# A change to a kernel

A Trainium2 kernel in raw Bass. Each change is traced through the code before it is run; then its result is given, and at the end why.

## The inputs

The reference program's inputs, by name, type and shape:

~~~text
L0_attn_x: float32 [2, 2048, 128]
L0_attn_wq: float32 [128, 1024]
L0_attn_wk_down: float32 [128, 64]
L0_attn_wv_down: float32 [128, 64]
L0_attn_wk_up: float32 [32, 128]
L0_attn_wv_up: float32 [32, 128]
L0_attn_wo: float32 [1024, 128]
L0_ffn_w1_w: float32 [512, 128]
L0_ffn_w1_s: float32 [512]
L0_ffn_w2_w: float32 [512, 128]
L0_ffn_w2_s: float32 [512]
L0_ffn_h1_w: float32 [512, 512]
L0_ffn_h1_s: float32 [512]
L0_ffn_h2_w: float32 [512, 512]
L0_ffn_h2_s: float32 [512]
L0_ffn_w3_w: float32 [128, 512]
L0_ffn_w3_s: float32 [128]
~~~

## The kernel

This version passes the check below. Parts that the changes do not touch are left out, as marked.

~~~python
import numpy as np
import concourse.bass as bass
from concourse import mybir
from contextlib import ExitStack
F32 = mybir.dt.float32
F32R = mybir.dt.float32r
BF16 = mybir.dt.bfloat16
F16 = mybir.dt.float16
ALU = mybir.AluOpType
ACT = mybir.ActivationFunctionType
AX = mybir.AxisListType
ds = bass.ds
P = 128
BATCH, SEQ, DM = 2, 2048, 128
TOK = BATCH * SEQ
HEADS, KV, HD, LAT = 8, 2, 128, 32
REP = HEADS // KV
HID = 512
FFN_W, FFN_COLS = {}, 0
for _name, _in, _out in (("w1", DM, HID), ("w2", DM, HID), ("h1", HID, HID), ("h2", HID, HID), ("w3", HID, DM)):
    FFN_W[_name] = (FFN_COLS, _in // 128, _out)
    FFN_COLS += _in // 128 * _out
EPS = 1e-5
GT = 512
TPG = GT // P
GROUPS = TOK // GT
QG = SEQ // GT
KT = SEQ // P
VW = LAT + 1
VPARTS = 3
# ... lines 31 to 36 left out
class Chain:
    def __init__(self, eng, sem, base=0):
        self.eng, self.sem, self.base, self.n = eng, sem, base, 0
    def __call__(self, ins):
# ... lines 41 to 47 stand in the diff
    with ExitStack() as keep:
        sb = lambda name, shape, dt: keep.enter_context(nc.sbuf_tensor(name, shape, dt))
        W = {}
        W["ident"] = sb("ident", [P, P], F32)
        W["identb"] = sb("identb", [P, P], BF16)
# ... lines 53 to 68 stand in the diff
        sem = lambda name: ctx.enter_context(nc.semaphore(name))
        psum = lambda name, shape: ctx.enter_context(nc.psum_tensor(name, shape, F32))
# ... lines 71 to 73 left out
        wvu_pad = sb("wvu_pad", [P, REP, REP, LAT], F32)
# ... lines 75 to 81 stand in the diff
        rstd = [sb(f"rstd{u}", [P, TPG], F32) for u in range(2)]
        xn = [sb(f"xn{u}", [P, TPG, DM], F32) for u in range(2)]
# ... lines 84 to 91 left out
        held = sb("held", [P, 1], F32)
# ... lines 93 to 96 left out
        psA = psum("psA", [P, KV, P])
        psW = psum("psW", [P, KV, P])
# ... lines 99 to 105 stand in the diff
        t_ready = sem("t_ready")
# ... lines 107 to 110 left out
        hi_ready = sem("hi_ready")
        lo_ready = sem("lo_ready")
        v_ready = sem("v_ready")
        vf_ready = sem("vf_ready")
        stored = [sem(f"stored{u}") for u in range(2)]
# ... lines 116 to 127 stand in the diff
                sp.dma_start(wvd_sb[:, :], wvd).then_inc(w_loaded, 16)
                sp.dma_start(wo_sb[:, :, :], wo.rearrange("(h d) m -> d h m", d=HD)).then_inc(w_loaded, 16)
# ... lines 130 to 139 stand in the diff
                    for u in range(2):
                        tok = ds(sp.snap((2 * i + u) * GT), GT)
                        tiles = ds(sp.snap((2 * i + u) * TPG), TPG)
                        sp.wait_ge(lo_ready, 3 * (2 * i + u + 2))
                        for c in range(KV):
                            sp.dma_start(q_dram[1, c * P:(c + 1) * P, tok], ql[u][:, c, :].bitcast(F32))\
                              .then_inc(stored[u], 16)
                            sp.dma_start(q_dram[0, c * P:(c + 1) * P, tok], qh[u][:, c, :].bitcast(F32))\
                              .then_inc(stored[u], 16)
                        sp.dma_start(k_dram[0, :, tok], kh[u][:, :].bitcast(F32)).then_inc(stored[u], 16)
                        sp.dma_start(k_dram[1, :, tok], kl[u][:, :].bitcast(F32)).then_inc(stored[u], 16)
                        sp.wait_ge(v_ready, 2 * i + u + 1)
# ... lines 152 to 164 stand in the diff
                pool.affine_select(out=W["ident"][:, :], in_=W["ident"][:, :], compare_op=ALU.not_equal, fill=1.0,
                                   base=0, pattern=[[-1, P]], channel_multiplier=1).then_inc(p1, 1)
                pool.wait_ge(p1, 2)
                pool.tensor_copy(W["identb"][:, :], W["ident"][:, :]).then_inc(consts, 1)
                def rstd_of(j, u):
                    pool.wait_ge(mv_ready, j + 1)
                    pool.tensor_tensor(ve[u][:, :], mv[u][:, :, 1], W["eps"][:, :], ALU.add).then_inc(p1, 1)
                    pool.wait_ge(p1, 2 + j + 1)
                    pool.tensor_tensor(rstd[u][:, :], ve[u][:, :], W["mhalf"][:, :], ALU.pow).then_inc(rstd_ready, 1)
                rstd_of(0, 0)
                with pool.Fori(0, GROUPS // 2) as i:
                    for u in range(2):
# ... lines 177 to 180 left out
                        part = [vp[u][:, :, :, VW * n:VW * n + LAT] for n in range(VPARTS)]
# ... lines 182 to 188 left out
            def _(act):
# ... lines 190 to 193 left out
                act.activation(W["wo_eff"][:, :, :], psW[:, :, :], ACT.Copy).then_inc(w_ready, 1)
                with act.Fori(0, GROUPS // 2) as i:
                    for u in range(2):
# ... lines 197 to 204 stand in the diff
                        for c in range(KV):
                            act.wait_ge(proj_ready, 4 * j + 2 + c)
                            act.activation(qh[u][:, c, :], psQ[c][:, :], ACT.Copy).then_inc(hi_ready, 1)
# ... lines 208 to 211 left out
            def _(dve):
# ... lines 213 to 217 left out
                dve.wait_ge(d1, 4)
# ... lines 219 to 228 stand in the diff
                    for t in range(TPG):
                        last = dve.bn_aggr(mv[u][:, t, :], bst[u][:, t, :])
                    last.then_inc(mv_ready, 1)
                def normalise(j, u):
# ... lines 233 to 241 stand in the diff
                    for u in range(2):
# ... lines 243 to 253 left out
            def _(pe):
# ... lines 255 to 288 left out
NP_BUF = 5
# ... lines 290 to 296 stand in the diff
        self.tiles, at = [], 0
        for kt in (first, first + 1):
# ... lines 299 to 302 left out
        self.first = first == 0
        self.last = first + 2 == TPG * (self.g + 1)
PAIRS = [Pair(job, first) for job in range(JOBS) for first in range(0, TPG * (job % QG + 1), 2)]
STEPS = len(PAIRS)
# ... lines 307 to 321 left out
def rest_columns(k):
    width = PAIRS[k % STEPS].width
    cut = int(width * POOL_SHARE) // 64 * 64
    return slice(0, cut), slice(cut, width)
def ended(p):
# ... lines 327 to 333 stand in the diff
        psum = lambda name, shape: ctx.enter_context(nc.psum_tensor(name, shape, F32))
        qs = [sb(f"qs{e}", [P, SEQ], F32R) for e in range(BATCH)]
        ks = [sb(f"ks{e}", [P, SEQ], F32R) for e in range(BATCH)]
# ... lines 337 to 354 left out
        v_loaded = [sem(f"v_loaded{e}") for e in range(BATCH)]
# ... lines 356 to 362 stand in the diff
        nmax_ready = sem("nmax_ready")
# ... lines 364 to 393 left out
        with nc.Block() as block:
            @block.sync
            def _(sp):
                def load_qk(h, e):
# ... lines 398 to 401 left out
                    for n, part in enumerate((0, 1, 0)):
                        sp.dma_start(ks[e][n * LAT:(n + 1) * LAT, :].bitcast(F32),
                                     k_dram[part, ds(h // REP * LAT, LAT), tok]).then_inc(qk_loaded[e], 16)
# ... lines 405 to 415 stand in the diff
                        sp.wait_ge(pv_done, FREE_P + h * STEPS + STEPS // BATCH * (e + 1))
                        load_v(h + 1, e)
            @block.gpsimd
            def _(pool):
# ... lines 420 to 429 left out
                def body(h, last):
                    for p in range(STEPS):
                        k = pair_at(p + LAG, last)
                        if k is not None:
                            take_rest(pool, k, h * STEPS + k, rest_columns(k)[0], rest_pool)
# ... lines 435 to 441 stand in the diff
            @block.scalar
            def _(act):
                act.sem_inc(exp_done, FREE_ST)
# ... lines 445 to 456 left out
                def body(h, last):
                    for p in range(STEPS + 1):
                        if p < STEPS and (k := pair_at(p + LAG, last)) is not None:
                            exponentials(k, h * STEPS + k)
                        for job, number in turns(p, h, last):
                            mrow(job, number)
                        if (job := ended(p)) is not None:
                            act.wait_ge(pv_done, FREE_P + h * STEPS + p + 1)
# ... lines 465 to 471 stand in the diff
                    mrow(job, job)
# ... lines 473 to 476 left out
            def _(dve):
# ... lines 478 to 517 left out
                def body(h, last):
                    for p in range(STEPS + 1):
                        for n in share(p, last):
                            maximum(n, h)
                        if p < STEPS:
                            k = pair_at(p + LAG - 1, last)
                            if k is not None:
# ... lines 525 to 530 stand in the diff
                    take_rest(dve, k, k, rest_columns(k)[1], rest_dve)
                heads(body)(dve)
            @block.tensor
            def _(pe):
                pe.sem_inc(pv_done, FREE_P)
                def scores_q(n, h):
# ... lines 537 to 542 left out
                    bank = s_max[n % 2]
# ... lines 544 to 597 left out
                def body(h, last):
                    turned = len(PRE_TURNS) + h * JOBS
                    for p in range(STEPS + 1):
                        chunks = share(p, last)
                        if chunks:
                            scores_q(chunks[0], h)
                        if p < STEPS and (k := pair_at(p + LAG, last)) is not None:
                            scores_k(k, h * STEPS + k, h)
                        for n in chunks[1:]:
                            scores_q(n, h)
                        if (job := ended(p - 1)) is not None:
                            turn_sums(job, h * JOBS + job, turned)
                        for _, number in turns(p, h, last):
                            turn_maxima(number, h * JOBS + ended_before(p))
                            turned = turned + 1
                        if p < STEPS:
                            multiply(p, h)
# ... lines 615 to 619 left out
                        turn_maxima(CHUNKS[n - TURN][0], 0)
# ... lines 621 to 634 stand in the diff
        mv = {n: sb(f"f_mv_{n}", [P, TPG, 2], F32) for n in "abo"}
# ... lines 636 to 658 stand in the diff
        rs = {n: sem(f"rstd_{n}") for n in "abo"}
        pc = {n: sem(f"pool_{n}") for n in "abo"}
# ... lines 661 to 672 stand in the diff
                    body(i, 2 * i + u, u)
# ... lines 674 to 735 stand in the diff
                            act.wait_ge(prod_done, MT * j + m - 1)
                        act.activation(sg[m % 2][:, :], ring[2 * m % 4][:, :], ACT.Silu, scale=W["s1"][:, m:m + 1])\
                           .then_inc(silu_done, 1)
# ... lines 739 to 833 stand in the diff
                                             start=(c == 0), stop=(c == KV - 1))
                    last.then_inc(ao_ready, 1)
                def n_turn(j):
                    pe.wait_ge(xn_ready, j + 1)
# ... lines 838 to 892 stand in the diff
    import concourse.bacc as bacc
# ... lines 894 to 905 stand in the diff
    aps = {n: nc.dram_tensor("in_" + n, a.shape, F32, kind="ExternalInput").ap() for n, a in ins.items()}
# ... lines 907 to 910 left out
~~~

## The check

Each version is built for the chip and then run in the instruction-level simulator with its race detector on. The run must end, and the outputs must be finite and agree with the reference within bounds. A version can fail by a data race, a semaphore race, a deadlock, NaN or inf, wrong values, a read of memory that it has not written, or a refusal by the build. The simulator fills memory that was never written with NaN and refuses most reads of bytes that still belong to an earlier tile. The race detector takes semaphore waits and drains, with what follows from them, as order. Queue order serves between TensorE's matmuls and transposes, except in the row-tile case below; on another engine it does not order a compute instruction's write after an earlier compute instruction's read, whatever the distance. It also counts as data races, when nothing orders them, two engines on one PSUM bank and 32-partition quadrant, reads included; two matmuls from different row tiles of one tiling mode into one bank and quadrant; and two Pool instructions in which different Q7 cores both read or both write the same 16 partitions, the cores being counted from each operand's start partition. A wait on an engine's compute instruction covers its earlier compute instructions. Most reads of SBUF or PSUM bytes last written under another tensor's name are refused, padding included.

## Change 1, to the kernel above

~~~diff
--- before.py
+++ after.py
@@ -41,7 +41,7 @@
         self.n += 1
         ins.then_inc(self.sem, 1)
         self.eng.wait_ge(self.sem, self.base + self.n)
-def layer(nc, x, wqT, wkd, wvd, wkuT, wvuT, wo, w1T, w2T, h1T, h2T, w3T, s1, s2, sh1, sh2, s3, out):
+def layer(nc, x, wqT, wkd, wvd, wkuT, wvuT, wo, ffn_w, s1, s2, sh1, sh2, s3, out):
     q_dram = nc.dram_tensor("q_parts", [2, HEADS * LAT, TOK], F32, kind="Internal").ap()
     k_dram = nc.dram_tensor("k_parts", [2, KV * LAT, TOK], F32, kind="Internal").ap()
     v_dram = nc.dram_tensor("v_parts", [P, KV, TOK // P, VC], BF16, kind="Internal").ap()
@@ -53,16 +53,20 @@
         W["mhalf"] = sb("mhalf", [P, TPG], F32)
         W["eps"] = sb("eps", [P, TPG], F32)
         W["wo_eff"] = sb("wo_eff", [P, KV, DM], F32)
-        for n, dt in (("raw", F32), ("hi", F32R), ("lo", F32R)):
-            W["w_" + n] = sb("ffn_w_" + n, [P, FFN_COLS], dt)
+        W["w_hi"] = sb("ffn_w_hi", [P, FFN_COLS], F32R)
+        W["w_lo"] = sb("ffn_w_lo", [P, FFN_COLS], F32R)
+        W["w_raw"] = sb("ffn_w_raw", [P, FFN_COLS // HEADS], F32)
+        W["w_cut"] = sb("ffn_w_cut", [P, FFN_COLS // HEADS], F32)
+        W["ones"] = sb("ones", [P, 1], F32)
+        W["x"] = sb("x_all", [P, TOK // P, DM], F32)
         W["s1"], W["s2"], W["sh1"], W["sh2"] = (sb("scale_" + n, [P, 4], F32) for n in ("w1", "w2", "h1", "h2"))
         W["s3"] = sb("scale_w3", [P, 1], F32)
         W["y"] = sb("y_lat", [P, BATCH * KT, HEADS * LAT], F32)
-        prepare(nc, W, x, wqT, wkd, wvd, wkuT, wvuT, wo, w1T, w2T, h1T, h2T, w3T, s1, s2, sh1, sh2, s3,
+        prepare(nc, W, x, wqT, wkd, wvd, wkuT, wvuT, wo, ffn_w, s1, s2, sh1, sh2, s3,
                 q_dram, k_dram, v_dram)
-        attend(nc, W, q_dram, k_dram, v_dram)
-        finish(nc, W, x, out)
-def prepare(nc, W, x, wqT, wkd, wvd, wkuT, wvuT, wo, w1T, w2T, h1T, h2T, w3T, s1, s2, sh1, sh2, s3,
+        attend(nc, W, ffn_w, q_dram, k_dram, v_dram)
+        finish(nc, W, out)
+def prepare(nc, W, x, wqT, wkd, wvd, wkuT, wvuT, wo, ffn_w, s1, s2, sh1, sh2, s3,
             q_dram, k_dram, v_dram):
     with ExitStack() as ctx:
         sb = lambda name, shape, dt: ctx.enter_context(nc.sbuf_tensor(name, shape, dt))
@@ -75,7 +79,6 @@
         wkd_sb = sb("wkd_sb", [P, KV * LAT], F32)
         wvd_sb = sb("wvd_sb", [P, KV * LAT], F32)
         q_w = sb("q_w", [P, KV, P], F32)
-        xs = [sb(f"xs{u}", [P, TPG, DM], F32) for u in range(2)]
         bst = [sb(f"bst{u}", [P, TPG, 6], F32) for u in range(2)]
         mv = [sb(f"mv{u}", [P, TPG, 2], F32) for u in range(2)]
         ve = [sb(f"ve{u}", [P, TPG], F32) for u in range(2)]
@@ -99,7 +102,7 @@
         w_loaded = sem("w_loaded")
         ffn_loaded = sem("ffn_loaded")
         consts = sem("consts")
-        x_loaded = [sem(f"x_loaded{u}") for u in range(2)]
+        x_loaded = sem("x_loaded")
         mv_ready = sem("mv_ready")
         rstd_ready = sem("rstd_ready")
         xn_ready = sem("xn_ready")
@@ -116,12 +119,16 @@
         d1 = sem("dve_chain")
         p1 = sem("pool_chain")
         v_chain = sem("v_chain")
+        X_LOADS = 4
+        XT = TOK // P // X_LOADS
+        def load_x(sp, n):
+            tiles = slice(n * XT, (n + 1) * XT)
+            sp.dma_start(W["x"][:, tiles, :], x[n * XT * P:(n + 1) * XT * P, :].rearrange("(t p) d -> p t d", p=P))\
+              .then_inc(x_loaded, 16)
         with nc.Block() as block:
             @block.sync
             def _(sp):
-                for j in range(2):
-                    sp.dma_start(xs[j][:, :, :], x[j * GT:(j + 1) * GT, :].rearrange("(t p) d -> p t d", p=P))\
-                      .then_inc(x_loaded[j], 16)
+                load_x(sp, 0)
                 sp.dma_start(wq_sb[:, :, :], wqT.rearrange("(h d) m -> d h m", d=HD)).then_inc(w_loaded, 16)
                 sp.dma_start(wku[:, :], wkuT).then_inc(w_loaded, 16)
                 sp.dma_start(wkd_sb[:, :], wkd).then_inc(w_loaded, 16)
@@ -130,10 +137,8 @@
                 sp.wait_ge(consts, 1)
                 for r in range(REP):
                     sp.dma_start(wvu_pad[:, r, r, :], wvuT).then_inc(w_loaded, 16)
-                for n, w in zip(FFN_W, (w1T, w2T, h1T, h2T, w3T)):
-                    at, k, m = FFN_W[n]
-                    sp.dma_start(W["w_raw"][:, at:at + k * m].rearrange("p (k m) -> p k m", k=k),
-                                 w.rearrange("(k p) m -> p k m", p=P)).then_inc(ffn_loaded, 16)
+                for n in range(1, X_LOADS):
+                    load_x(sp, n)
                 for n, s in (("s1", s1), ("s2", s2), ("sh1", sh1), ("sh2", sh2), ("s3", s3)):
                     sp.dma_start(W[n][:, :], s).then_inc(ffn_loaded, 16)
                 with sp.Fori(0, GROUPS // 2) as i:
@@ -152,13 +157,14 @@
                         sp.dma_start(v_dram[:, :, tiles, :], vp[u][:, :, :, :]).then_inc(stored[u], 16)
                 for u in range(2):
                     sp.wait_ge(stored[u], STORES * 16 * (GROUPS // 2 + 1))
-                    sp.wait_ge(x_loaded[u], 16 * (GROUPS // 2 + 1))
-                sp.wait_ge(ffn_loaded, 16 * 10)
+                sp.wait_ge(ffn_loaded, 16 * 5)
             @block.gpsimd
             def _(pool):
                 pool.memset(wvu_pad[:, :, :, :], 0.0).then_inc(consts, 1)
                 pool.memset(W["mhalf"][:, :], -0.5)
                 pool.memset(W["eps"][:, :], EPS)
+                pool.memset(W["ones"][:, :], 1.0)
+                pool.memset(W["w_cut"][:, :], 0.0)
                 pool.memset(zeros[:, :, :, :], 0.0)
                 pool.memset(W["ident"][:, :], 0.0).then_inc(p1, 1)
                 pool.wait_ge(p1, 1)
@@ -197,8 +203,6 @@
                         j = 2 * i + u
                         act.wait_ge(t_ready, j + 1)
                         act.activation(xnT[u][:, :], psT[:, :], ACT.Copy).then_inc(xnT_ready, 1)
-                        act.dma_start(xs[u][:, :, :], x[ds((j + 2) % GROUPS * GT, GT), :]
-                                      .rearrange("(t p) d -> p t d", p=P)).then_inc(x_loaded[u], 16)
                         act.wait_ge(stored[u], STORES * 16 * (i + 1))
                         act.wait_ge(proj_ready, 4 * j + 1)
                         act.activation(kh[u][:, :], psK[0:KV * LAT, :], ACT.Copy).then_inc(hi_ready, 1)
@@ -219,10 +223,11 @@
                 for u in range(2):
                     dve.sem_inc(stored[u], STORES * 16)
                 dve.sem_inc(lo_ready, 3)
+                def x_tile(j, t):
+                    return W["x"][:, ds(j % GROUPS * TPG + t, 1), :].rearrange("p o d -> p (o d)")
                 def moments(j, i, u):
-                    dve.wait_ge(x_loaded[u], 16 * (i + 1))
-                    for t in range(TPG):
-                        last = dve.bn_stats(bst[u][:, t, :], xs[u][:, t, :])
+                    for t in range(TPG):
+                        last = dve.bn_stats(bst[u][:, t, :], x_tile(j, t))
                     last.then_inc(d1, 1)
                     dve.wait_ge(d1, 4 + j + 1)
                     dve.memset(held[:, :], 0.0)
@@ -233,9 +238,10 @@
                     dve.wait_ge(mv_ready, j + 1)
                     dve.wait_ge(rstd_ready, j + 1)
                     for t in range(TPG):
-                        last = dve.tensor_scalar(xn[u][:, t, :], xs[u][:, t, :], mv[u][:, t, 0:1],
+                        last = dve.tensor_scalar(xn[u][:, t, :], x_tile(j, t), mv[u][:, t, 0:1],
                                                  rstd[u][:, t:t + 1], ALU.subtract, ALU.mult)
                     last.then_inc(xn_ready, 1)
+                dve.wait_ge(x_loaded, 16 * X_LOADS)
                 moments(0, 0, 0)
                 normalise(0, 0)
                 with dve.Fori(0, GROUPS // 2) as i:
@@ -290,7 +296,7 @@
 JOBS = BATCH * QG
 LEAD = 28
 TURN = 2
-POOL_SHARE = 0.75
+POOL_SHARE = 0.88
 class Pair:
     def __init__(self, job, first):
         self.job, self.e, self.g = job, job // QG, job % QG
@@ -327,7 +333,7 @@
     return PAIRS[p].job if 0 <= p < STEPS and PAIRS[p].last else None
 def ended_before(p):
     return sum(1 for m in range(p) if ended(m) is not None)
-def attend(nc, W, q_dram, k_dram, v_dram):
+def attend(nc, W, ffn_w, q_dram, k_dram, v_dram):
     with ExitStack() as ctx:
         sb = lambda name, shape, dt: ctx.enter_context(nc.sbuf_tensor(name, shape, dt))
         sem = lambda name: ctx.enter_context(nc.semaphore("a_" + name))
@@ -356,7 +362,8 @@
         consts = sem("consts")
         pool_chain = sem("pool_chain")
         dve_start = sem("dve_start")
-        w_hi_ready, w_lo_ready = sem("w_hi_ready"), sem("w_lo_ready")
+        w_loaded = sem("w_loaded")
+        w_hi_ready, w_lo_ready, cut_noted = sem("w_hi_ready"), sem("w_lo_ready"), sem("cut_noted")
         smax_ready = sem("smax_ready")
         max_done = sem("max_done")
         nmax_chain = sem("nmax_chain")
@@ -405,11 +412,17 @@
                 def load_v(h, e):
                     sp.dma_start(vs[e][:, :, :], v_dram[:, ds(h // REP, 1), e * KT:(e + 1) * KT, :]
                                  .rearrange("p o t c -> p (o t) c")).then_inc(v_loaded[e], 16)
+                def load_w(h):
+                    sp.dma_start(W["w_raw"][:, :], ffn_w[:, ds(h * (FFN_COLS // HEADS), FFN_COLS // HEADS)])\
+                      .then_inc(w_loaded, 16)
                 for e in range(BATCH):
                     load_qk(0, e)
                 for e in range(BATCH):
                     load_v(0, e)
+                load_w(0)
                 with sp.Fori(0, HEADS - 1) as h:
+                    sp.wait_ge(w_lo_ready, h + 1)
+                    load_w(h + 1)
                     for e in range(BATCH):
                         sp.wait_ge(st_ready, h * STEPS + STEPS // BATCH * (e + 1))
                         load_qk(h + 1, e)
@@ -435,7 +448,7 @@
                         if p == 2:
                             pool.wait_ge(w_hi_ready, h + 1)
                             part = ds(h * (FFN_COLS // HEADS), FFN_COLS // HEADS)
-                            pool.tensor_tensor(W["w_lo"][:, part], W["w_raw"][:, part],
+                            pool.tensor_tensor(W["w_lo"][:, part], W["w_raw"][:, :],
                                                W["w_hi"][:, part].bitcast(F32), ALU.subtract)\
                                 .then_inc(w_lo_ready, 1)
                 heads(body)(pool)
@@ -465,7 +478,8 @@
                             act.activation(acc_sb[job % 2][:, :], acc[0:VC, :], ACT.Copy).then_inc(acc_copied, 1)
                         if p == 0:
                             part = ds(h * (FFN_COLS // HEADS), FFN_COLS // HEADS)
-                            act.activation(W["w_hi"][:, part], W["w_raw"][:, part], ACT.Copy)\
+                            act.wait_ge(w_loaded, 16 * (h + 1))
+                            act.activation(W["w_hi"][:, part], W["w_raw"][:, :], ACT.Copy)\
                                .then_inc(w_hi_ready, 1)
                 act.wait_ge(consts, 2)
                 for job in PRE_TURNS:
@@ -525,6 +539,12 @@
                                 take_rest(dve, k, h * STEPS + k, rest_columns(k)[1], rest_dve)
                         if (job := ended(p - 1)) is not None:
                             weigh(job, h)
+                        if p == STEPS // 2:
+                            dve.wait_ge(w_lo_ready, h + 1)
+                            part = ds(h * (FFN_COLS // HEADS), FFN_COLS // HEADS)
+                            dve.scalar_tensor_tensor(out=W["w_cut"][:, :], in0=W["w_lo"][:, part].bitcast(F32),
+                                                     scalar=0.0, in1=W["w_cut"][:, :], op0=ALU.not_equal,
+                                                     op1=ALU.max).then_inc(cut_noted, 1)
                 for n in range(LEAD):
                     maximum(n, 0)
                 for k in range(LAG - 1):
@@ -621,14 +641,13 @@
                 for k in range(LAG):
                     scores_k(k, k, 0)
                 heads(body)(pe)
-def finish(nc, W, x, out):
+def finish(nc, W, out):
     with ExitStack() as ctx:
         sb = lambda name, shape, dt: ctx.enter_context(nc.sbuf_tensor(name, shape, dt))
         sem = lambda name: ctx.enter_context(nc.semaphore("f_" + name))
         psum = lambda name, shape: ctx.enter_context(nc.psum_tensor(name, shape, F32))
         MT = HID // P
         two = range(2)
-        xs = [sb(f"f_xs{u}", [P, TPG, DM], F32) for u in two]
         ys = [sb(f"f_ys{u}", [P, TPG, HEADS * LAT], F32) for u in two]
         yT = sb("f_yT", [P, KV, GT], F32)
         stats = {n: sb(f"f_stats_{n}", [P, TPG, 6], F32) for n in "abo"}
@@ -636,23 +655,27 @@
         ve = {n: sb(f"f_ve_{n}", [P, TPG], F32) for n in "abo"}
         rstd = {n: sb(f"f_rstd_{n}", [P, TPG], F32) for n in "abo"}
         nrm = sb("f_nrm", [P, TPG, DM], F32)
-        x1 = [sb(f"f_x1{u}", [P, TPG, DM], F32) for u in two]
         xn = sb("f_xn", [P, TPG, DM], F32)
-        xh = [sb(f"f_xh{u}", [P, GT], F32R) for u in two]
-        xl = [sb(f"f_xl{u}", [P, GT], F32R) for u in two]
+        xh = sb("f_xh", [P, GT], F32R)
+        xl = sb("f_xl", [P, GT], F32R)
         sg = [sb(f"f_sg{n}", [P, GT], F32) for n in two]
-        full = [sb(f"f_full{n}", [P, GT], F32) for n in two]
+        full = sb("f_full", [P, MT, GT], F32)
         hi = [sb(f"f_hi{n}", [P, MT, GT], F32R) for n in two]
         lo = [sb(f"f_lo{n}", [P, MT, GT], F32R) for n in two]
         oT = sb("f_oT", [P, GT], F32)
-        held = sb("f_held", [P, 1], F32)
-        on = [sb(f"f_on{u}", [P, TPG, DM], F32) for u in two]
+        on = sb("f_on", [P, TPG, DM], F32)
         res = [sb(f"f_res{u}", [P, TPG, DM], F32) for u in two]
+        held = {n: sb("f_held_" + n, [P, 1], F32) for n in "abox"}
+        held_p = sb("f_held_p", [P, 1], F32)
+        cut = sb("f_cut", [P, 1], F32)
+        cut_count = sb("f_cut_count", [1, 1], mybir.dt.int32)
         ring = [psum(f"f_ring{n}", [P, GT]) for n in range(4)]
-        psY = [psum(f"f_psY{c}", [P, TPG, P]) for c in range(KV)]
+        psY = psum("f_psY", [P, TPG, P])
+        psO = psum("f_psO", [P, TPG, P])
         psX = psum("f_psX", [P, TPG, DM])
         psN = psum("f_psN", [P, GT])
-        loaded = [sem(f"loaded{u}") for u in two]
+        y_banks = (psY, psO)
+        y_loaded = [sem(f"y_loaded{u}") for u in two]
         y_turned, yT_ready, ao_ready = sem("y_turned"), sem("yT_ready"), sem("ao_ready")
         st = {n: sem(f"stats_{n}") for n in "abo"}
         mv_ready = {n: sem(f"mv_ready_{n}") for n in "abo"}
@@ -661,12 +684,20 @@
         nrm_ready, x1_ready, xn_ready = sem("nrm_ready"), sem("x1_ready"), sem("xn_ready")
         n_turned, xh_ready, xl_ready = sem("n_turned"), sem("xh_ready"), sem("xl_ready")
         in_ready, silu_done, prod_done = sem("in_ready"), sem("silu_done"), sem("prod_done")
-        hid_ready, gelu_done, hi_ready, lo_ready = sem("hid_ready"), sem("gelu_done"), sem("hi_ready"), sem("lo_ready")
+        hid_ready, gelu_done, hi_ready = sem("hid_ready"), sem("gelu_done"), sem("hi_ready")
+        lo_dve, lo_pool = sem("lo_dve"), sem("lo_pool")
         o_ready, oT_ready, o_turned, on_ready = sem("o_ready"), sem("oT_ready"), sem("o_turned"), sem("on_ready")
         res_ready = sem("res_ready")
         stored = [sem(f"stored{u}") for u in two]
-        LAYERS = 3
-        PARTS = LAYERS * MT
+        cut_found, cut_counted, cut_known = sem("cut_found"), sem("cut_counted"), sem("cut_known")
+        HIGHS, LOWS_DVE, LOWS_POOL = 3 * MT, MT // 2 + 2 * MT, MT // 2
+        def wait_low(eng, j, layer, m):
+            if layer == 0 and m % 2 == 0:
+                eng.wait_ge(lo_pool, LOWS_POOL * j + m // 2 + 1)
+            elif layer == 0:
+                eng.wait_ge(lo_dve, 1 + LOWS_DVE * j + (m + 1) // 2)
+            else:
+                eng.wait_ge(lo_dve, 1 + LOWS_DVE * j + MT // 2 + (layer - 1) * MT + m + 1)
         def groups(eng, body):
             with eng.Fori(0, GROUPS // 2) as i:
                 for u in two:
@@ -674,62 +705,87 @@
         with nc.Block() as block:
             @block.sync
             def _(sp):
-                def load(j, u):
-                    sp.dma_start(xs[u][:, :, :], x[ds(j * GT, GT), :].rearrange("(t p) d -> p t d", p=P))\
-                      .then_inc(loaded[u], 16)
-                    sp.dma_start(ys[u][:, :, :], W["y"][:, ds(j * TPG, TPG), :]).then_inc(loaded[u], 16)
-                load(0, 0)
+                def load_y(j, u):
+                    sp.dma_start(ys[u][:, :, :], W["y"][:, ds(j % GROUPS * TPG, TPG), :]).then_inc(y_loaded[u], 16)
+                for j in range(4):
+                    if j >= 2:
+                        sp.wait_ge(y_turned, KV * (j - 1))
+                    load_y(j, j % 2)
                 def body(i, j, u):
-                    sp.wait_ge(x1_ready, j + 1)
-                    load((j + 1) % GROUPS, 1 - u)
-                    sp.wait_ge(res_ready, j + 1)
-                    sp.dma_start(out[ds(j * GT, GT), :].rearrange("(t p) d -> p t d", p=P), res[u][:, :, :])\
-                      .then_inc(stored[u], 16)
+                    sp.wait_ge(y_turned, KV * (j + 3))
+                    load_y(j + 4, u)
+                    sp.wait_ge(res_ready, 1 + j + 1)
+                    sp.dma_start(out[ds(j * GT, GT), :].rearrange("(t p) d -> p t d", p=P), res[1 - u][:, :, :])\
+                      .then_inc(stored[1 - u], 16)
                 groups(sp, body)
                 for u in two:
-                    sp.wait_ge(stored[u], 16 * (GROUPS // 2 + 1))
+                    sp.wait_ge(y_loaded[u], 16 * (2 + GROUPS // 2))
+                sp.wait_ge(stored[0], 16 * (2 + GROUPS // 2))
+                sp.wait_ge(stored[1], 16 * (1 + GROUPS // 2))
             @block.gpsimd
             def _(pool):
-                for u in two:
-                    pool.sem_inc(stored[u], 16)
-                def rstd_of(n, j):
-                    pool.wait_ge(mv_ready[n], j + 1)
+                pool.sem_inc(stored[0], 32)
+                pool.sem_inc(stored[1], 16)
+                def rstd_of(n, count):
+                    pool.wait_ge(mv_ready[n], count)
                     pool.tensor_tensor(ve[n][:, :], mv[n][:, :, 1], W["eps"][:, :], ALU.add).then_inc(pc[n], 1)
-                    pool.wait_ge(pc[n], j + 1)
+                    pool.wait_ge(pc[n], count)
                     pool.tensor_tensor(rstd[n][:, :], ve[n][:, :], W["mhalf"][:, :], ALU.pow).then_inc(rs[n], 1)
-                def front(j, i, u):
-                    rstd_of("a", j)
+                def carry():
+                    pool.tensor_tensor(held_p[:, :], W["ones"][:, :], W["ones"][:, :], ALU.mult)
+                def x_group(j):
+                    return W["x"][:, ds(j % GROUPS * TPG, TPG), :]
+                def add_attention(j):
                     pool.wait_ge(nrm_ready, j + 1)
-                    pool.tensor_tensor(x1[u][:, :, :], xs[u][:, :, :], nrm[:, :, :], ALU.add).then_inc(x1_ready, 1)
-                    rstd_of("b", j)
-                pool.wait_ge(loaded[0], 32)
-                front(0, 0, 0)
+                    carry()
+                    pool.tensor_tensor(x_group(j), x_group(j), nrm[:, :, :], ALU.add).then_inc(x1_ready, 1)
+                def add_ffn(j, i, u):
+                    pool.wait_ge(on_ready, j + 1)
+                    pool.wait_ge(stored[u], 16 * (i + 1))
+                    carry()
+                    pool.tensor_tensor(res[u][:, :, :], x_group(j + GROUPS - 1), on[:, :, :], ALU.add)\
+                        .then_inc(res_ready, 1)
+                def low(j, m):
+                    pool.wait_ge(hi_ready, HIGHS * j + m + 1)
+                    pool.tensor_tensor(lo[0][:, m, :], full[:, m, :], hi[0][:, m, :].bitcast(F32), ALU.subtract)\
+                        .then_inc(lo_pool, 1)
+                rstd_of("a", 1)
+                add_attention(0)
+                rstd_of("b", 1)
                 def body(i, j, u):
-                    pool.wait_ge(loaded[1 - u], 32 * (i + u + 1))
-                    front(j + 1, i + u, 1 - u)
-                    rstd_of("o", j)
-                    pool.wait_ge(on_ready, 1 + j + 1)
-                    pool.wait_ge(stored[u], 16 * (i + 1))
-                    pool.tensor_tensor(res[u][:, :, :], x1[u][:, :, :], on[u][:, :, :], ALU.add)\
-                        .then_inc(res_ready, 1)
+                    low(j, 0)
+                    low(j, 2)
+                    rstd_of("a", 1 + j + 1)
+                    add_attention(j + 1)
+                    rstd_of("o", j + 1)
+                    rstd_of("b", 1 + j + 1)
+                    add_ffn(j, i, u)
                 groups(pool, body)
+                rstd_of("o", GROUPS + 1)
+                add_ffn(GROUPS, GROUPS // 2, 0)
             @block.scalar
             def _(act):
-                act.sem_inc(oT_ready, 1)
                 def y_out(j):
                     for c in range(KV):
                         act.wait_ge(y_turned, KV * j + c + 1)
-                        act.activation(yT[:, c, :], psY[c][:, :, :].rearrange("p t q -> p (t q)"), ACT.Copy)\
+                        act.activation(yT[:, c, :], y_banks[c][:, :, :].rearrange("p t q -> p (t q)"), ACT.Copy)\
                            .then_inc(yT_ready, 1)
-                def n_out(j, u):
+                def n_out(j):
                     act.wait_ge(n_turned, j + 1)
-                    act.activation(xh[u][:, :], psN[:, :], ACT.Copy).then_inc(xh_ready, 1)
+                    act.activation(xh[:, :], psN[:, :], ACT.Copy).then_inc(xh_ready, 1)
+                def o_out(j):
+                    act.wait_ge(o_ready, j + 1)
+                    act.wait_ge(o_turned, j + 1)
+                    act.wait_ge(xl_ready, j + 1)
+                    act.activation(oT[:, :], psN[:, :], ACT.Copy, scale=W["s3"][:, 0:1]).then_inc(oT_ready, 1)
                 y_out(0)
-                n_out(0, 0)
+                y_out(1)
+                n_out(0)
                 def body(i, j, u):
                     def high(m):
                         act.wait_ge(prod_done, MT * j + m + 1)
-                        act.activation(hi[0][:, m, :], full[m % 2][:, :], ACT.Copy).then_inc(hi_ready, 1)
+                        act.activation(hi[0][:, m, :], full[:, m, :], ACT.Copy).then_inc(hi_ready, 1)
+                    o_out(j)
                     for m in range(MT):
                         act.wait_ge(in_ready, 2 * (MT * j + m) + 1)
                         if m >= 2:
@@ -739,95 +795,114 @@
                         if m >= 1:
                             high(m - 1)
                     high(MT - 1)
-                    y_out(j + 1)
                     for layer, scale in ((1, "sh1"), (2, "sh2")):
                         for m in range(MT):
                             act.wait_ge(hid_ready, 2 * MT * j + (layer - 1) * MT + m + 1)
                             s = W[scale][:, m:m + 1]
                             act.activation(hi[layer % 2][:, m, :], ring[m][:, :], ACT.Gelu, scale=s)\
                                .then_inc(hi_ready, 1)
-                            act.wait_ge(lo_ready, PARTS * j + layer * MT + m - 1)
-                            act.activation(full[m % 2][:, :], ring[m][:, :], ACT.Gelu, scale=s)\
-                               .then_inc(gelu_done, 1)
-                    act.wait_ge(o_ready, j + 1)
-                    act.activation(oT[:, :], ring[0][:, :], ACT.Copy, scale=W["s3"][:, 0:1]).then_inc(oT_ready, 1)
-                    n_out(j + 1, 1 - u)
+                            wait_low(act, j, layer - 1, m)
+                            act.activation(full[:, m, :], ring[m][:, :], ACT.Gelu, scale=s).then_inc(gelu_done, 1)
+                            if layer == 2 and m == 1:
+                                n_out(j + 1)
+                    y_out(j + 2)
                 groups(act, body)
+                o_out(GROUPS)
             @block.vector
             def _(dve):
-                dve.sem_inc(on_ready, 1)
-                def moments(n, j, src):
-                    for t in range(TPG):
-                        last = dve.bn_stats(stats[n][:, t, :], src[:, t, :])
+                dve.sem_inc(lo_dve, 1)
+                dve.reduce_max(cut[:, :], W["w_cut"][:, :], AX.X).then_inc(cut_found, 1)
+                dve.wait_ge(cut_counted, 1)
+                dve.tensor_copy(cut_count[0:1, 0:1], psO[0:1, 0, 0:1]).then_inc(cut_known, 1)
+                def moments(n, count, src):
+                    for t in range(TPG):
+                        last = dve.bn_stats(stats[n][:, t, :], src(t))
                     last.then_inc(st[n], 1)
-                    dve.wait_ge(st[n], j + 1)
-                    dve.memset(held[:, :], 0.0)
+                    dve.wait_ge(st[n], count)
+                    dve.memset(held[n][:, :], 0.0)
                     for t in range(TPG):
                         last = dve.bn_aggr(mv[n][:, t, :], stats[n][:, t, :])
                     last.then_inc(mv_ready[n], 1)
-                def normalise(n, j, dst, src, done):
-                    dve.wait_ge(mv_ready[n], j + 1)
-                    dve.wait_ge(rs[n], j + 1)
-                    for t in range(TPG):
-                        last = dve.tensor_scalar(dst[:, t, :], src[:, t, :], mv[n][:, t, 0:1],
+                def normalise(n, count, dst, src, done):
+                    dve.wait_ge(mv_ready[n], count)
+                    dve.wait_ge(rs[n], count)
+                    for t in range(TPG):
+                        last = dve.tensor_scalar(dst[:, t, :], src(t), mv[n][:, t, 0:1],
                                                  rstd[n][:, t:t + 1], ALU.subtract, ALU.mult)
                     last.then_inc(done, 1)
-                def front(j, u):
-                    def first():
-                        dve.wait_ge(ao_ready, j + 1)
-                        moments("a", j, psX)
-                    def second():
-                        normalise("a", j, nrm, psX, nrm_ready)
-                    def third():
-                        dve.wait_ge(x1_ready, j + 1)
-                        moments("b", j, x1[u])
-                    def fourth():
-                        normalise("b", j, xn, x1[u], xn_ready)
-                    return first, second, third, fourth
-                def n_low(j, u):
+                def attention_moments(j):
+                    dve.wait_ge(ao_ready, j + 1)
+                    moments("a", j + 1, lambda t: psX[:, t, :])
+                def attention_normalise(j):
+                    normalise("a", j + 1, nrm, lambda t: psX[:, t, :], nrm_ready)
+                def x1_tile(j):
+                    return lambda t: W["x"][:, ds(j % GROUPS * TPG + t, 1), :].rearrange("p o d -> p (o d)")
+                def x1_moments(j):
+                    dve.wait_ge(x1_ready, j + 1)
+                    dve.memset(held["x"][:, :], 0.0)
+                    moments("b", j + 1, x1_tile(j))
+                def x1_normalise(j):
+                    normalise("b", j + 1, xn, x1_tile(j), xn_ready)
+                def output_moments(j):
+                    dve.wait_ge(o_turned, 1 + j + 1)
+                    moments("o", j + 1, lambda t: psO[:, t, :])
+                def output_normalise(j):
+                    normalise("o", j + 1, on, lambda t: psO[:, t, :], on_ready)
+                def n_low(j):
                     dve.wait_ge(xh_ready, j + 1)
-                    dve.tensor_tensor(xl[u][:, :], psN[:, :], xh[u][:, :].bitcast(F32), ALU.subtract)\
-                       .then_inc(xl_ready, 1)
-                for step in front(0, 0):
-                    step()
-                n_low(0, 0)
+                    dve.tensor_tensor(xl[:, :], psN[:, :], xh[:, :].bitcast(F32), ALU.subtract).then_inc(xl_ready, 1)
+                attention_moments(0)
+                attention_normalise(0)
+                x1_moments(0)
+                x1_normalise(0)
+                n_low(0)
                 def body(i, j, u):
                     def low(layer, m):
-                        dve.wait_ge(hi_ready, PARTS * j + layer * MT + m + 1)
+                        dve.wait_ge(hi_ready, HIGHS * j + layer * MT + m + 1)
                         if layer:
                             dve.wait_ge(gelu_done, 2 * MT * j + (layer - 1) * MT + m + 1)
-                        dve.tensor_tensor(lo[layer % 2][:, m, :], full[m % 2][:, :],
-                                          hi[layer % 2][:, m, :].bitcast(F32), ALU.subtract).then_inc(lo_ready, 1)
+                        dve.tensor_tensor(lo[layer % 2][:, m, :], full[:, m, :], hi[layer % 2][:, m, :].bitcast(F32),
+                                          ALU.subtract).then_inc(lo_dve, 1)
+                    dve.wait_ge(lo_dve, 1 + LOWS_DVE * j)
                     for m in range(MT):
                         dve.wait_ge(in_ready, 2 * (MT * j + m) + 2)
-                        if m >= 2:
-                            dve.wait_ge(lo_ready, PARTS * j + m - 1)
                         dve.wait_ge(silu_done, MT * j + m + 1)
-                        dve.scalar_tensor_tensor(out=full[m % 2][:, :], in0=ring[2 * m % 4 + 1][:, :],
+                        dve.scalar_tensor_tensor(out=full[:, m, :], in0=ring[2 * m % 4 + 1][:, :],
                                                  scalar=W["s2"][:, m:m + 1], in1=sg[m % 2][:, :],
                                                  op0=ALU.mult, op1=ALU.mult).then_inc(prod_done, 1)
-                        if m >= 1:
-                            low(0, m - 1)
-                    low(0, MT - 1)
-                    for m in range(MT):
-                        low(1, m)
-                    for m, step in zip(range(MT), front(j + 1, 1 - u)):
-                        step()
-                        low(2, m)
-                    n_low(j + 1, 1 - u)
-                    dve.wait_ge(o_turned, j + 1)
-                    moments("o", j, psY[0])
-                    normalise("o", j, on[u], psY[0], on_ready)
+                        if m == 2:
+                            low(0, 1)
+                    low(0, 3)
+                    attention_moments(j + 1)
+                    low(1, 0)
+                    attention_normalise(j + 1)
+                    low(1, 1)
+                    output_moments(j)
+                    low(1, 2)
+                    x1_moments(j + 1)
+                    low(1, 3)
+                    output_normalise(j)
+                    low(2, 0)
+                    x1_normalise(j + 1)
+                    low(2, 1)
+                    n_low(j + 1)
+                    low(2, 2)
+                    low(2, 3)
                 groups(dve, body)
+                output_moments(GROUPS)
+                output_normalise(GROUPS)
             @block.tensor
             def _(pe):
-                def y_turn(u):
-                    for c in range(KV):
-                        for t in range(TPG):
-                            last = pe.transpose(psY[c][:, t, :], ys[u][:, t, c * P:(c + 1) * P], W["ident"][:, :])
-                        last.then_inc(y_turned, 1)
+                pe.sem_inc(o_ready, 1)
+                pe.sem_inc(o_turned, 1)
+                def y_turn(i, u, c):
+                    pe.wait_ge(y_loaded[u], 16 * (i + 1))
+                    for t in range(TPG):
+                        last = pe.transpose(y_banks[c][:, t, :], ys[u][:, t, c * P:(c + 1) * P], W["ident"][:, :])
+                    last.then_inc(y_turned, 1)
                 def project(j):
                     pe.wait_ge(yT_ready, KV * (j + 1))
+                    pe.wait_ge(nrm_ready, j)
                     for t in range(TPG):
                         for c in range(KV):
                             last = pe.matmul(psX[:, t, :], yT[:, c, t * P:(t + 1) * P], W["wo_eff"][:, c, :],
@@ -838,55 +913,78 @@
                     for t in range(TPG):
                         last = pe.transpose(psN[:, t * P:(t + 1) * P], xn[:, t, :], W["ident"][:, :])
                     last.then_inc(n_turned, 1)
-                def product(bank, w, k, m, high, low, first, last):
-                    at, _, outs = FFN_W[w]
-                    at += k * outs + m * P
-                    wh, wl = W["w_hi"][:, at:at + P], W["w_lo"][:, at:at + P]
-                    pe.matmul(bank, wh, high, start=first, stop=False)
-                    pe.matmul(bank, wl, high, start=False, stop=False)
-                    return pe.matmul(bank, wh, low, start=False, stop=last)
-                pe.wait_ge(loaded[0], 32)
-                y_turn(0)
+                def o_turn(j):
+                    pe.wait_ge(oT_ready, j + 1)
+                    for t in range(TPG):
+                        last = pe.transpose(psO[:, t, :], oT[:, t * P:(t + 1) * P], W["ident"][:, :])
+                    last.then_inc(o_turned, 1)
+                def feed_forward(low_weights):
+                    def product(bank, w, k, m, high, low, first, last):
+                        at, _, outs = FFN_W[w]
+                        at += k * outs + m * P
+                        wh, wl = W["w_hi"][:, at:at + P], W["w_lo"][:, at:at + P]
+                        pe.matmul(bank, wh, high, start=first, stop=False)
+                        if low_weights:
+                            pe.matmul(bank, wl, high, start=False, stop=False)
+                        return pe.matmul(bank, wh, low, start=False, stop=last)
+                    def hidden(w, layer, j, m, ks):
+                        for k in ks:
+                            if m == 0 or (m == 1 and k == MT - 1):
+                                pe.wait_ge(hi_ready, HIGHS * j + (layer - 1) * MT + k + 1)
+                                wait_low(pe, j, layer - 1, k)
+                            last = product(ring[m][:, :], w, k, m, hi[(layer - 1) % 2][:, k, :],
+                                           lo[(layer - 1) % 2][:, k, :], k == 0, k == MT - 1)
+                        if ks[-1] == MT - 1:
+                            last.then_inc(hid_ready, 1)
+                    def body(i, j, u):
+                        pe.wait_ge(xh_ready, j + 1)
+                        pe.wait_ge(xl_ready, j + 1)
+                        for m in range(MT):
+                            if m >= 2:
+                                pe.wait_ge(prod_done, MT * j + m - 1)
+                            for n, w in enumerate(("w1", "w2")):
+                                product(ring[2 * m % 4 + n][:, :], w, 0, m, xh[:, :], xl[:, :], True, True)\
+                                    .then_inc(in_ready, 1)
+                        project(j + 1)
+                        o_turn(j)
+                        for layer, w in ((1, "h1"), (2, "h2")):
+                            if layer == 1:
+                                pe.wait_ge(prod_done, MT * j + MT - 1)
+                            hidden(w, layer, j, 0, range(MT - 1))
+                            hidden(w, layer, j, 1, range(MT - 1))
+                            hidden(w, layer, j, 0, [MT - 1])
+                            hidden(w, layer, j, 1, [MT - 1])
+                            if layer == 2:
+                                n_turn(j + 1)
+                            hidden(w, layer, j, 2, range(MT))
+                            hidden(w, layer, j, 3, range(MT))
+                        pe.wait_ge(on_ready, j + 1)
+                        pe.wait_ge(xl_ready, 1 + j + 1)
+                        for k in range(MT):
+                            if k == MT - 1:
+                                for c in range(KV):
+                                    y_turn(i + 1, u, c)
+                            pe.wait_ge(hi_ready, HIGHS * j + 2 * MT + k + 1)
+                            wait_low(pe, j, 2, k)
+                            last = product(psN[:, :], "w3", k, 0, hi[0][:, k, :], lo[0][:, k, :],
+                                           k == 0, k == MT - 1)
+                        last.then_inc(o_ready, 1)
+                    groups(pe, body)
+                pe.wait_ge(cut_found, 1)
+                pe.matmul(psO[0:1, 0, 0:1], cut[:, :], W["ones"][:, :], start=True, stop=True).then_inc(cut_counted, 1)
+                pe.wait_ge(cut_known, 1)
+                for c in range(KV):
+                    y_turn(0, 0, c)
                 project(0)
+                for c in range(KV):
+                    y_turn(0, 1, c)
                 n_turn(0)
-                def body(i, j, u):
-                    pe.wait_ge(xh_ready, j + 1)
-                    pe.wait_ge(xl_ready, j + 1)
-                    pe.wait_ge(oT_ready, j + 1)
-                    for m in range(MT):
-                        if m >= 2:
-                            pe.wait_ge(prod_done, MT * j + m - 1)
-                        for n, w in enumerate(("w1", "w2")):
-                            product(ring[2 * m % 4 + n][:, :], w, 0, m, xh[u][:, :], xl[u][:, :], True, True)\
-                                .then_inc(in_ready, 1)
-                    pe.wait_ge(loaded[1 - u], 32 * (i + u + 1))
-                    pe.wait_ge(on_ready, j + 1)
-                    y_turn(1 - u)
-                    for layer, w in ((1, "h1"), (2, "h2")):
-                        for m in range(MT):
-                            if layer == 1 and m in (0, 2):
-                                pe.wait_ge(prod_done, MT * j + 3 + m // 2)
-                            for k in range(MT):
-                                if m == 0:
-                                    pe.wait_ge(hi_ready, PARTS * j + (layer - 1) * MT + k + 1)
-                                    pe.wait_ge(lo_ready, PARTS * j + (layer - 1) * MT + k + 1)
-                                last = product(ring[m][:, :], w, k, m, hi[(layer - 1) % 2][:, k, :],
-                                               lo[(layer - 1) % 2][:, k, :], k == 0, k == MT - 1)
-                            last.then_inc(hid_ready, 1)
-                        if layer == 1:
-                            project(j + 1)
-                    for k in range(MT):
-                        pe.wait_ge(hi_ready, PARTS * j + 2 * MT + k + 1)
-                        pe.wait_ge(lo_ready, PARTS * j + 2 * MT + k + 1)
-                        last = product(ring[0][:, :], "w3", k, 0, hi[0][:, k, :], lo[0][:, k, :],
-                                       k == 0, k == MT - 1)
-                    last.then_inc(o_ready, 1)
-                    n_turn(j + 1)
-                    pe.wait_ge(oT_ready, 1 + j + 1)
-                    for t in range(TPG):
-                        last = pe.transpose(psY[0][:, t, :], oT[:, t * P:(t + 1) * P], W["ident"][:, :])
-                    last.then_inc(o_turned, 1)
-                groups(pe, body)
+                any_low = pe.value_load(cut_count[0:1, 0:1], min_val=0, max_val=P)
+                with pe.If(any_low == 0):
+                    feed_forward(False)
+                with pe.Else():
+                    feed_forward(True)
+                o_turn(GROUPS)
 def kernel(L0_attn_x, L0_attn_wq, L0_attn_wk_down, L0_attn_wv_down, L0_attn_wk_up, L0_attn_wv_up, L0_attn_wo,
            L0_ffn_w1_w, L0_ffn_w1_s, L0_ffn_w2_w, L0_ffn_w2_s, L0_ffn_h1_w, L0_ffn_h1_s, L0_ffn_h2_w, L0_ffn_h2_s,
            L0_ffn_w3_w, L0_ffn_w3_s):
@@ -894,12 +992,12 @@
     from concourse.bass_utils import run_bass_kernel_spmd
     f = lambda a: np.ascontiguousarray(np.asarray(a))
     column = lambda s: f(np.asarray(s).reshape(-1, P).T)
+    tiles = lambda w: np.asarray(w).T.reshape(-1, P, np.asarray(w).shape[0]).transpose(1, 0, 2).reshape(P, -1)
     ins = {
         "x": f(L0_attn_x).reshape(TOK, DM), "wqT": f(np.asarray(L0_attn_wq).T), "wkd": f(L0_attn_wk_down),
         "wvd": f(L0_attn_wv_down), "wkuT": f(np.asarray(L0_attn_wk_up).T), "wvuT": f(np.asarray(L0_attn_wv_up).T),
-        "wo": f(L0_attn_wo), "w1T": f(np.asarray(L0_ffn_w1_w).T), "w2T": f(np.asarray(L0_ffn_w2_w).T),
-        "h1T": f(np.asarray(L0_ffn_h1_w).T), "h2T": f(np.asarray(L0_ffn_h2_w).T),
-        "w3T": f(np.asarray(L0_ffn_w3_w).T), "s1": column(L0_ffn_w1_s), "s2": column(L0_ffn_w2_s),
+        "wo": f(L0_attn_wo), "ffn_w": np.concatenate([tiles(w) for w in (L0_ffn_w1_w, L0_ffn_w2_w, L0_ffn_h1_w,
+                                                                  L0_ffn_h2_w, L0_ffn_w3_w)], axis=1), "s1": column(L0_ffn_w1_s), "s2": column(L0_ffn_w2_s),
         "sh1": column(L0_ffn_h1_s), "sh2": column(L0_ffn_h2_s), "s3": column(L0_ffn_w3_s),
     }
     nc = bacc.Bacc("TRN2", target_bir_lowering=False, num_devices=1)
~~~

### Trace

1. Hunks in order.
 - `layer`/`prepare`: five weight inputs become `ffn_w`. `w_raw` shrinks to 704 columns (5632/8); `w_cut`, `ones` and `x_all` [P,32,128] are new.
 - `prepare`: `xs` goes; `x_loaded` becomes one semaphore with four loads; ACT's prefetch DMA goes; `x_tile` is indexed by group.
 - `attend`: `POOL_SHARE` becomes 0.88; `load_w` per head; `w_loaded`; a DVE op into `w_cut` at `p == STEPS // 2`.
 - `finish`: `W["x"]` is updated in place; psY/psO serve y and o; psN also takes w3; `full` has four slots; `lo_ready` splits into `lo_pool`/`lo_dve`; the output is one group late; PE gets `If`/`Else` on `cut_count`.
 - Host: `tiles` packs the weights.

2. Space. Persistent: 22528 bytes of raw become 2816 + 2816 + 4 + 16384 = 22020. `prepare` loses `xs`. `finish` loses xs, x1, half of xh/xl and one `on`, and gains 4096 in `full`, so it shrinks. PSUM in `finish`: 4 ring + psY + psO + psX + psN = 8 banks. Space closes.

3. `ffn_w` layout. `w.T.reshape(-1, P, out).transpose(1, 0, 2).reshape(P, -1)` equals the old "(k p) m -> p k m", concatenated in `FFN_W` order. The columns match.

4. `prepare` x. Does any read come before its load? `dve.wait_ge(x_loaded, 16 * X_LOADS)` asks for 64, all four loads, before `moments(0, 0, 0)`. Did the removed per-group wait also order DVE's WARs? `bst` is covered by `normalise` waiting on `mv_ready`. `mv` of group j-1 is read before PE's transposes and `xn` by them, and their results reach DVE again through `hi_ready` and the low parts. Lines 243–253 are left out, so that order rests on the low parts of j-1 preceding the moments of j+1. SP's final `x_loaded` wait goes with the ACT DMAs it counted. At the last trip, `j % GROUPS` wraps to group 0, which is loaded.

5. `attend` weights. `w_raw` is overwritten after `sp.wait_ge(w_lo_ready, h + 1)`. Pool's subtraction waits for `w_hi_ready`, so both readers are done. ACT waits 16*(h+1), and load h+1 starts only after that wait was met, so no two loads mix. The last load is h=7, issued in trip 6. Pool reaches p=2 of head h before SP's trip needs `STEPS // BATCH * (e + 1)` scores, so no cycle arises.

6. `w_cut`. Pool's memset lies in an earlier block. Is the RAW from head h to h+1 ordered, given that `cut_noted` is never waited on? A whole head of DVE, PE and ACT handshakes lies between (`maximum` to `max_done` to PE and back), and a wait on a later DVE compute instruction covers earlier compute ones. In and out are the same addresses of one elementwise instruction, and both SBUF inputs start at partition 0. `not_equal` then `max` accumulates a 0/1 mark. Share 0.88: width 1024 gives 896/128, 896 gives 768/128, 384 gives 320/64; neither part is empty. `take_rest` is left out.

7. Cut count. `reduce_max` increments `cut_found`; PE multiplies [128,1] by [128,1] into `psO[0:1, 0, 0:1]`; DVE converts to int32; PE waits for `cut_known` before `y_turn` writes psO. The count is 0 to 128, as `max_val=P` allows. If it is zero, the skipped `wl` products are all zero, so both arms give the same values. The form `pe.If`/`pe.Else` is not settled by the printed lines.

8. y loads. Prologue turns make `y_turned` 4; body j brings it to 2(j+3). SP waits exactly for that before reloading `ys[u]`. Group j+2 waits on `16 * (i + 2)`; for j=7 that is 80 on ys1, met by groups 1, 3, 5, 7, 9. The final total per buffer is 96, agreeing with `16 * (2 + GROUPS // 2)`.

9. Output counts. `add_ffn(0)` makes a dummy in res[0]; SP at j waits `res_ready` j+2 and stores res[1-u]. `stored[0]` starts at 32: j=2 needs 32 (the dummy is never stored), j=4 needs 48 (SP's j=1 store), and the last needs 80 (three stores). The end is 96 and 80, as waited.

10. psN. `n_turn(j+1)` follows `o_turn(j)`, which waited for `oT_ready`, so `o_out(j)` has read. `n_low` waits for `xh_ready`. w3 waits for `xl_ready` j+2. `o_out` waits for `o_ready` and `xl_ready`. No two engines meet there. In trip 0 `o_out(0)` reads `n_turn(0)` data, written and finite.

11. psO. `o_turn(j)` follows `o_out(j)`, itself later on ACT than `y_out(j+1)`. DVE's two reads end with `on_ready`, and PE waits `on_ready, j + 1` before `y_turn`. The TensorE queue orders its own writes. Closed. psX: `pe.wait_ge(nrm_ready, j)` makes `project(j+1)` wait for j+1. `yT`: `y_out(1)` waits for a turn issued after `project(0)`.

12. Low counts. DVE makes 10 per group: (0,1), (0,3), four, four. `wait_low` gives offsets 1, 2, then 2+m+1, then 6+m+1. Pool makes two. `full[:, m]`: ACT's Gelu waits the previous layer's low; the product waits `1 + LOWS_DVE * j`. `lo[0]` by Pool waits for `hi_ready`, whose ACT source came after `o_ready`. Rings: h1 m=0 and 1 wait for product 3; m=2 and 3 come after `hi_ready` for k=3, hence product 4. h2 ring[m] comes after low(1, ·), which waited for `gelu_done`.

13. Deadlock in the second layer? PE issues h2 m=0,1, then `n_turn(j+1)`. DVE does low(2,0), `x1_normalise`, low(2,1), `n_low`. ACT does m=0,1, then `n_out`, then m=2. Pool's order a, add, o, b matches DVE's attention, output moments, x1 moments, output normalise. No cycle.

14. In-place x. `add_attention(8)` rewrites group 0, but `add_ffn(1)` read it long before, with handshakes between; `add_ffn(8)` reads group 15 % 8 = 7, written in body 6. `on` rewritten by `output_normalise(j)`: DVE had waited `rs["a"]` j+2, a Pool instruction after `add_ffn(j-1)`. `nrm` is covered by `x1_ready`.

15. Epilogue: `o_out(8)` needs `o_ready` 9, `o_turned` 9, `xl_ready` 9; each is 1+8 increments. DVE then needs `o_turned` 10, given by `o_turn(GROUPS)`.

16. No fault is found. The riskiest new access is psO, shared by count, y and o; `pe.wait_ge(on_ready, j + 1)` together with `oT_ready` closes it. What remains is the builder's view of the PE branch and the unseen lines. The forecast is a pass.

Verdict before the run: it passes the check (chance of passing: 77 in 100).

### Result

The version passed the check.

## Why change 1 passed

A near version failed with a data race:

~~~text
PsumBankConflict: PSUM bank conflict (core 0): DVE READ(f_psN) and the earlier Activation READ(f_psN) both use PSUM bank 7, partitions 0-31, and nothing orders them: the earlier instruction is Activation instruction #504 and engine DVE is only synchronized with Activation instructions through #503.
Prior Instruction I-4515 : ACT Activation wait:S[f_o_turned]>=R[Activation_tmp_4511] out=[dt.float32@f_oT_set:[[512, 128], [1, 512]]] in=[dt.float32@f_psN_set:[[512, 128], [1, 512]], 0, dt.float32@scale_w3_set:[[1, 128], [1, 1]], 0] func=ActivationFunctionType.Copy  update:S[f_oT_ready]++1
[cut]
~~~

From that version to this one (the hunks that bear on the fault; 4 others are left out):

~~~diff
--- before.py
+++ after.py
@@ -775,4 +777,5 @@
                     act.wait_ge(o_ready, j + 1)
                     act.wait_ge(o_turned, j + 1)
+                    act.wait_ge(xl_ready, j + 1)
                     act.activation(oT[:, :], psN[:, :], ACT.Copy, scale=W["s3"][:, 0:1]).then_inc(oT_ready, 1)
                 y_out(0)
~~~

The easiest place to break is `psN` in trip 0. `pe.sem_inc(o_ready, 1)` and `pe.sem_inc(o_turned, 1)` preset both counts, so both waits of `o_out(0)` can pass without any PE or DVE work. ACT then reads `psN` right after `n_out(0)`, while `n_low(0)` on DVE may still read the same bank; DVE waits only on `xh_ready`, which `n_out(0)` raises.

`act.wait_ge(xl_ready, j + 1)` holds `o_out(0)` until `n_low(0)` is done. In later trips `o_ready` already implies it, because PE waits `pe.wait_ge(xl_ready, 1 + j + 1)` before the w3 products.

The near version lacks that ACT wait. Its message gives the ACT read as a Copy scaled by `scale_w3` that updates `f_oT_ready`, which is `o_out`; `n_low` is the only DVE reader of `psN`. Activation #503 and #504 being neighbours fits `n_out(0)` and `o_out(0)`. The deciding rule is in the message and the PSUM page of the Trainium skill: two engines on one bank and quadrant conflict, two reads included.

On a chip. No chip run of this version is shown, and a pass in the simulator leaves that open.

The trace in hindsight. The forecast was right. Step 10 decided it: it listed "`o_out` waits for `o_ready` and `xl_ready`", and step 15 recounted `xl_ready` to 9. Step 10 did not say that the presets leave `o_ready` powerless in trip 0, so that `xl_ready` alone orders the two reads; step 16 ranked `psO` above this bank. Step 4 rested on left-out lines 243–253, and step 6 on left-out handshakes, widths and `take_rest`. The pass settles, for the simulator, the doubt over `pe.If`/`pe.Else` in step 7 and the left-out orders in steps 4 and 6.

To carry over. When a loop body is rotated so that its first trip runs on preset semaphore counts, check for each shared PSUM bank which wait still orders two engines' reads in that first trip, since a preset count proves no work done.
